# A change to a kernel

A Trainium2 kernel in raw Bass. Each change is traced through the code before it is run; then its result is given, and at the end why.

## The inputs

The reference program's inputs, by name, type and shape:

~~~text
L0_attn_a_h: float32 [8, 512, 128]
L0_attn_a_Wl: float32 [128, 128]
L0_attn_a_Wr: float32 [128, 128]
L0_attn_a_att_l: float32 [1, 16]
L0_attn_a_att_r: float32 [1, 16]
L0_attn_a_Wf: float32 [128, 128]
L0_attn_a_ln_gamma: float32 [128]
L0_attn_a_ln_beta: float32 [128]
L0_attn_b_Wq: float32 [128, 128]
L0_attn_b_Wk: float32 [128, 128]
L0_attn_b_Wv: float32 [128, 128]
L0_attn_b_Wo: float32 [128, 128]
L0_attn_b_bo: float32 [128]
L0_ffn_router_w: float32 [8, 128]
L0_ffn_w1: float32 [8, 128, 512]
L0_ffn_w2: float32 [8, 512, 128]
~~~

## The kernel

This version passes the check below. Parts that the changes do not touch are left out, as marked.

~~~python
from contextlib import ExitStack, contextmanager
import numpy as np
import concourse.bass as bass
from concourse import mybir
P = 128
D = 128
B, N = 8, 512
TILES = B * N // P
GT = N // P
GROUPS = TILES // GT
HA = 8
HDA = D // HA
HB = 16
HDB = D // HB
E = 8
FF = 512
FC = FF // P
TOPK = 2
SLOTS = B * N * TOPK
SGT = 4
SG = SGT * P
SGROUPS = SLOTS // SG
ST = SLOTS // P
EPS = 1e-5
PARTS = 3
KROWS = PARTS * PARTS * HDB
KR1 = KROWS + 1
QUAD = 4
NQUAD = HB // QUAD
STEPS = GT * NQUAD
VW = HDB + 1
NEG = -1.0e30
F32 = mybir.dt.float32
BF16 = mybir.dt.bfloat16
I32 = mybir.dt.int32
ALU = mybir.AluOpType
ACT = mybir.ActivationFunctionType
AX_X = mybir.AxisListType.X
class Chain:
    def __init__(self, eng, sem):
        self.eng, self.sem, self.base, self.n = eng, sem, 0, 0
    def did(self, ins):
        ins.then_inc(self.sem, 1)
        self.n += 1
    def settle(self):
        self.eng.wait_ge(self.sem, self.base + self.n)
    @contextmanager
    def turn(self, i, per):
        start, self.base = self.n, i * per
        yield
        assert self.n - start == per, (self.n - start, per)
        self.n = start
    def after(self, turns, per):
        self.base, self.n = 0, self.n + turns * per
def tables():
    p, t, k = np.arange(P), np.arange(TILES), np.arange(TOPK)
    f = np.float32
    c = {}
    c["ident"] = np.eye(P, dtype=f)
    c["before"] = (p[:, None] < p[None, :]).astype(f)
    c["iota"] = np.tile(np.arange(P, dtype=f), (P, 1))
    c["entry"] = (TOPK * (P * t[None, None, :] + p[:, None, None]) + k[None, :, None]).astype(f).reshape(P, -1)
    c["order"] = np.tile((E - np.arange(E)).astype(f), (P, 1))
    c["head_of"] = (p[:, None] // HDA == np.arange(HA)[None, :]).astype(f)
    c["causal"] = (p[None, :] <= p[:, None]).astype(np.int32)
    c["causal_t"] = (p[:, None] <= p[None, :]).astype(f)
    inv = (f(1.0) / np.power(f(10000.0), np.arange(0, HDB, 2, dtype=f) / f(HDB))).astype(f)
    ang = np.arange(N, dtype=f)[:, None] * inv[None, :]
    ang = np.concatenate([ang, ang], -1).T.astype(f)
    sign = np.where(np.arange(HDB) < HDB // 2, -1.0, 1.0)[:, None]
    cos, sin = np.cos(ang.astype(np.float64)), np.sin(ang.astype(np.float64)) * sign
    for name, s in (("q", HDB ** -0.5), ("k", 1.0)):
        c["cos" + name] = np.repeat(cos * s, HB, 0).astype(f)
        c["sin" + name] = np.repeat(sin * s, HB, 0).astype(f)
    c["mark"] = np.full((1, HB * P), NEG, dtype=f)
    return c
def hybrid_block(nc, a, out):
    with ExitStack() as ctx:
        def sb(name, shape, dt=F32):
            return ctx.enter_context(nc.sbuf_tensor("sb_" + name, shape, dt))
        def sem(name):
            return ctx.enter_context(nc.semaphore(name))
        def sems(name, n):
            return [sem(f"{name}{k}") for k in range(n)]
        def psum(name, cols):
            return ctx.enter_context(nc.psum_tensor(name, [P, cols], F32))
        ps_s = [psum("ps_s0", 1024), psum("ps_s1", 1024)]
        bank = [ps_s[0][:, 0:512], ps_s[0][:, 512:1024], ps_s[1][:, 0:512], ps_s[1][:, 512:1024]]
# ... lines 89 to 91 left out
        C = {k: sb("c_" + k, [P, w]) for k, w in c_shapes.items()}
        causal = sb("causal", [P, P], I32)
        W = {k: sb(k, [P, D]) for k in ("WrT", "WfT", "WqT", "WqrT", "WkT", "WkrT", "WvT", "WoT")}
# ... lines 95 to 116 left out
        HAB = GROUPS * HA
# ... lines 118 to 149 left out
        xg = sb("xg", [P, 4, SGT, D])
        xs = sb("xs", [P, 2, SG])
        hid = sb("hid", [P, FC, SG])
        ys = sb("ys", [P, 4, SGT, D])
        yb = sb("yb", [P, 2, GT, TOPK * D])
        rot = sb("rot", [P, 2, 2, N])
        qk = sb("qk", [P, 2, N])
        part = sb("part", [P, 2, PARTS, N], BF16)
        vE = sb("vE", [P, TILES + 1, HB * VW])
        qb = h[:].rearrange("p t d -> p (t d)").bitcast(BF16).rearrange("p (j c) -> p j c", j=GT)
        kb = sb("kb", [P, GT + 1, HB * P], BF16)
        nm = sb("nm", [P, 2, QUAD])
        pb = xg[:, 0:2]
        pT = xg[:, 2:4].rearrange("p u k q -> p u (k q)")
        pTc = ys[:, 0:2].rearrange("p u k q -> p u (k q)")
        vp = sb("vp", [P, 2, HB * VW])
        vd = sb("vd", [P, 2, HB * VW])
        rden = sb("rden", [P, 2, HB])
        ob = sb("ob", [P, 2, D])
        oT = sb("oT", [P, 2, P])
        markf = sb("markf", [P, 1])
        def dram(name, shape, dt=F32):
            return nc.dram_tensor(name, shape, dt).ap()
# ... lines 173 to 192 left out
        fills = sem("fills")
# ... lines 194 to 235 left out
        mark_ready = sem("mark_ready")
        qk_in = sems("qk_in", GT)
        s_ready = sem("s_ready")
        nm_ready = sem("nm_ready")
        p_ready = sem("p_ready")
        pT_ready = sem("pT_ready")
        pT_copied = sem("pT_copied")
        pTc_ready = sem("pTc_ready")
        vt_ready = sem("vt_ready")
        pv_done = sem("pv_done")
        o_ready = sem("o_ready")
        oT_ready = sem("oT_ready")
        oT_copied = sem("oT_copied")
        wo_done = sem("wo_done")
        out_done = sem("out_done")
        xnT_read = {0: fr_ready, 1: lg_ready[1], 2: v_ready, 3: lg_ready[3]}
        block = ctx.enter_context(nc.Block())
        NCONST = len(C) + 1 + len(W) + 5
        def tile(t):
            return bass.ds(t, 1)
        def flat(ap):
            return ap.rearrange("p a d -> p (a d)")
        @block.sync
        def _(sp):
# ... lines 260 to 263 left out
            for k in C:
                sp.dma_start(C[k][:], a["c_" + k]).then_inc(const_in, 16)
            sp.dma_start(causal[:], a["c_causal"]).then_inc(const_in, 16)
            for k in W:
                sp.dma_start(W[k][:], a[k]).then_inc(const_in, 16)
            sp.dma_start(rwT[:], a["rwT"]).then_inc(const_in, 16)
            sp.dma_start(attr[:], a["attr"]).then_inc(const_in, 16)
            for dst, k in ((gamma, "gamma"), (beta, "beta"), (bo, "bo")):
                sp.dma_start(dst[:], a[k].broadcast_to([P, D])).then_inc(const_in, 16)
            def ffn(r):
                n = r // 2
                sp.sem_inc(xn_saved[r], 2)
                rows = xn_dram[n].rearrange("(t p) d -> p t d", p=P)
                with sp.Fori(0, GROUPS // 2) as i:
                    for u in range(2):
                        g = i * 2 + u
                        sp.wait_ge(xn_ready[r], g + 1)
                        sp.dma_start(rows[:, bass.ds(g * GT, GT), :], xn[:, u]).then_inc(xn_out[r], 16)
                        sp.wait_ge(xn_out[r], g * 16 + 16)
                        sp.sem_inc(xn_saved[r], 1)
                sp.sem_inc(ys_free[r], 4)
                w1r = a["w1"].rearrange("e d f -> d e f")
                w2r = a["w2"].rearrange("e (c f) d -> f e c d", f=P)
                def load_expert(e, u):
                    sp.dma_start(w1b[:, u], flat(w1r[:, tile(e), :])).then_inc(w_in[r][u], 16)
                    sp.dma_start(w2b[:, u], w2r[:, tile(e)].rearrange("f e c d -> f (e c) d")).then_inc(w_in[r][u], 16)
                for u in range(2):
                    load_expert(u, u)
                with sp.Fori(0, SGROUPS // 4) as i:
                    for k in range(4):
                        sp.wait_ge(y_out[r][k], i * (16 * SGT) + 16 * SGT)
                        sp.sem_inc(ys_free[r], 1)
                        if k % 2 == 1:
                            sp.wait_ge(y_ready[r], i * 4 + k + 1)
                            load_expert((i * 2 + 2 + k // 2) % E, k // 2)
                for u in range(2):
                    sp.wait_ge(w_in[r][u], 32 * (E // 2 + 1))
                yr = y_dram[n].rearrange("(t p k) d -> p t (k d)", p=P, k=TOPK)
                with sp.Fori(0, GROUPS // 2) as i:
                    for u in range(2):
                        g = i * 2 + u
                        sp.wait_ge(x_done[r], g + 1)
                        sp.dma_start(yb[:, u], yr[:, bass.ds(g * GT, GT), :]).then_inc(yb_in[r][u], 16)
# ... lines 307 to 317 left out
            def load_qk(g, j):
                t = g * GT + j
                for c in range(PARTS):
                    rows = slice(c * PARTS * HDB, (c + 1) * PARTS * HDB)
                    qsrc = q_dram[:, tile(t)].rearrange("a t d h n -> a (t d) (h n)")
                    ksrc = k_dram[c:c + 1, tile(t)].rearrange("c t d h n -> c (t d) (h n)")
                    sp.dma_start(qb[rows, j], qsrc).then_inc(qk_in[j], 16)
                    sp.dma_start(kb[rows, j + 1], ksrc.broadcast_to([PARTS, HDB, HB * P])).then_inc(qk_in[j], 16)
# ... lines 326 to 339 left out
        def _(pool):
            ch = Chain(pool, pool_chain)
            def hold(s, value):
                pool.wait_ge(s, value)
                pool.sem_inc(spacer["pool"], 1)
# ... lines 345 to 349 left out
            def make_rstd(r):
                pool.wait_ge(stats_done[r], GROUPS)
                pool.tensor_tensor(rstd[:], vareps[:], neghalf[:], ALU.pow).then_inc(rstd_ready[r], 1)
# ... lines 353 to 367 left out
            def ffn(r):
                n = r // 2
                make_rstd(r)
                if r == 1:
                    pool.memset(vE[:], 1.0).then_inc(fills, 1)
                    pool.memset(qb, 1.0).then_inc(fills, 1)
                    pool.memset(kb[:], 0.0).then_inc(fills, 1)
                pool.wait_ge(index_ready[r], 1)
                def columns(G, k):
                    ch.did(pool.tensor_copy(tcol[:, k], token_i[:, bass.ds(G * SGT, SGT)]))
                    ch.did(pool.tensor_copy(ecol[:, k], entry_i[:, bass.ds(G * SGT, SGT)]))
                def gather(k):
                    for j in range(SGT):
                        pool.indirect_dma_start(xg[:, k, j, :], None, xn_dram[n],
                                                bass.IndirectOffsetOnAxis(ap=tcol[:, k, j:j + 1], axis=0))\
                            .then_inc(g_in[r][k], 16)
                def scatter(k):
                    for j in range(SGT):
                        pool.indirect_dma_start(y_dram[n], bass.IndirectOffsetOnAxis(ap=ecol[:, k, j:j + 1], axis=0),
                                                ys[:, k, j, :], None).then_inc(y_out[r][k], 16)
                def settle_hold():
                    ch.settle()
                    pool.sem_inc(spacer["pool"], 1)
                pool.wait_ge(xn_saved[r], GROUPS + 2)
                for k in range(2):
                    columns(k, k)
                ch.settle()
                for k in range(2):
                    gather(k)
                def turn(i, last):
                    for k in range(4):
                        G = i * 4 + k
                        if not (last and k >= 2):
                            k2 = (k + 2) % 4
                            hold(xgT_ready[r], G + 3)
                            hold(ys_free[r], G + 3)
                            columns(G + 2, k2)
                            settle_hold()
                            gather(k2)
                        hold(ys_ready[r], G + 1)
                        scatter(k)
                turns = SGROUPS // 4
                with pool.Fori(0, turns - 1) as i:
                    with ch.turn(i, 8):
                        turn(i, False)
                ch.after(turns - 1, 8)
                turn(turns - 1, True)
                for k in range(4):
                    pool.wait_ge(y_out[r][k], 16 * SGT * turns)
# ... lines 417 to 419 left out
            with pool.Fori(0, GROUPS) as g:
                for m in range(2):
                    pool.wait_ge(part1, g * 2 + m + 1)
                    pool.tensor_tensor(qk[:, m], qk[:, m], part[:, m, 0], ALU.subtract).then_inc(rest1, 1)
                for m in range(2):
                    pool.wait_ge(part2, g * 2 + m + 1)
                    pool.tensor_tensor(part[:, m, 2], qk[:, m], part[:, m, 1], ALU.subtract).then_inc(part3, 1)
            pool.wait_ge(xn_ready[2], GROUPS)
            pool.tensor_tensor(x[:], x[:], bo[:].unsqueeze(1).broadcast_to([P, TILES, D]), ALU.add)\
                .then_inc(bo_added, 1)
            pool.wait_ge(v_copied, GROUPS)
            with pool.Fori(0, GROUPS) as g:
                for s in range(STEPS):
                    j = s // NQUAD
                    if s % NQUAD == 0:
                        hold(pv_done, (g * STEPS + s) - 2 * NQUAD + NQUAD + STEPS)
                        t = g * GT + j
                        pool.tensor_copy(vp[:, j % 2], vE[:, tile(t), :].rearrange("p t c -> p (t c)")).then_inc(vt_ready, 1)
                        pool.tensor_tensor(vd[:, j % 2], vE[:, tile(t + 1), :].rearrange("p t c -> p (t c)"),
                                           vE[:, tile(t), :].rearrange("p t c -> p (t c)"), ALU.subtract)\
                            .then_inc(vt_ready, 1)
                    pool.wait_ge(pT_copied, g * STEPS + s + 1)
                    pool.tensor_tensor(pTc[:, s % 2].rearrange("p (k q) -> p k q", q=P),
                                       pT[:, s % 2].rearrange("p (k q) -> p k q", q=P),
                                       C["causal_t"][:].unsqueeze(1).broadcast_to([P, QUAD, P]), ALU.mult)\
                        .then_inc(pTc_ready, 1)
            ffn(3)
        @block.scalar
        def _(act):
            ch = Chain(act, act_chain)
            def hold(s, value):
                act.wait_ge(s, value)
                act.sem_inc(spacer["act"], 1)
            def copy_xT(r, g, u):
                act.wait_ge(xnT_read[r], g + 1)
                act.wait_ge(xT_ready[r], g + 3)
                act.activation(xnT[:, u], bank[u], ACT.Copy).then_inc(xnT_ready[r], 1)
            with act.Fori(0, GROUPS // 2) as i:
                for u in range(2):
# ... lines 459 to 462 left out
            act.wait_ge(a_pe, 1)
            act.activation(paT[:], bank[5][:, 0:GT * HAB], ACT.Copy).then_inc(a_act, 1)
            act.wait_ge(a_pe, 2)
            act.activation(GT_sb[:], bank[6][:, 0:HAB], ACT.Copy).then_inc(a_act, 1)
            for b in range(2):
                act.wait_ge(a_pe, 4 + b)
                act.activation(fh[:, b * GT:(b + 1) * GT, :].rearrange("p a d -> p (a d)"), bank[b], ACT.Copy)\
                    .then_inc(a_act, 1)
            def ffn(r):
                with act.Fori(0, GROUPS // 2) as i:
                    for u in range(2):
                        copy_xT(r, i * 2 + u, u)
                act.wait_ge(wd_ready[r], 1)
                act.activation(wts[:, 1], wts[:, 1], ACT.Exp).then_inc(we_ready[r], 1)
                with act.Fori(0, SGROUPS) as G:
                    for c in range(FC):
                        act.wait_ge(h_ready[r], G * FC + (c + 1))
                        act.activation(hid[:, c], bank[1 + c], ACT.Gelu).then_inc(gelu_done[r], 1)
            ffn(1)
            act.dma_start(markf[0:1, :], a["c_mark"][:, 0:1]).then_inc(mark_in, 16)
            act.wait_ge(mark_in, 16)
            act.wait_ge(fills, 3)
            act.activation(pT[0:1, 0, :].bitcast(BF16)[:, 0:P], zeros[0:1, 0:P], ACT.Identity, bias=markf[0:1, :])\
                .then_inc(mark_made, 1)
            act.wait_ge(mark_made, 1)
            for hh in range(HB):
                act.dma_start(kb[KROWS:KR1, 0, hh * P:(hh + 1) * P], pT[0:1, 0, :].bitcast(BF16)[:, 0:P]).then_inc(mark_in, 16)
            act.wait_ge(mark_in, 16 * (HB + 1))
            act.sem_inc(mark_ready, 1)
            with act.Fori(0, GROUPS // 2) as i:
                for u in range(2):
# ... lines 494 to 496 left out
                    act.activation(
                        vE[:, bass.ds(g * GT + 1, GT), :].rearrange("p t (h c) -> p (t h) c", c=VW)[:, :, 0:HDB],
                        bank[6 + u].rearrange("p (th c) -> p th c", c=HDB), ACT.Copy).then_inc(v_copied, 1)
                    for m in range(2):
                        act.wait_ge(parts_free, g + 1)
                        act.wait_ge(qk_ready, g * 2 + m + 1)
                        act.activation(part[:, m, 0], qk[:, m], ACT.Copy).then_inc(part1, 1)
                    for m in range(2):
                        act.wait_ge(rest1, g * 2 + m + 1)
                        act.activation(part[:, m, 1], qk[:, m], ACT.Copy).then_inc(part2, 1)
            with act.Fori(0, GROUPS) as g:
                for s in range(STEPS):
                    par = s % 2
                    act.wait_ge(nm_ready, g * STEPS + s + 1)
                    for k in range(QUAD):
                        ins = act.activation(pb[:, par, k, :], ps_s[par][:, 2 * k * P:(2 * k + 1) * P], ACT.Exp,
                                             bias=nm[:, par, k:k + 1])
                    ins.then_inc(p_ready, 1)
                    if s % NQUAD == 2 and s >= NQUAD:
                        j = s // NQUAD - 1
                        act.wait_ge(oT_ready, g * GT + (j + 1))
                        act.activation(oT[:, j % 2], bank[6 + j % 2][:, 256:384], ACT.Copy).then_inc(oT_copied, 1)
                act.wait_ge(oT_ready, g * GT + GT)
                act.activation(oT[:, (GT - 1) % 2], bank[6 + (GT - 1) % 2][:, 256:384], ACT.Copy).then_inc(oT_copied, 1)
            ffn(3)
        @block.vector
        def _(dve):
            chains = iter(dve_chain)
            def new_chain():
                return Chain(dve, next(chains))
            def hold(s, value):
                dve.wait_ge(s, value)
                dve.sem_inc(spacer["dve"], 1)
            def stats(ch, src, g, done):
                for j in range(GT):
                    ch.did(dve.bn_stats(stat6[:, j, :], flat(src[:, tile(g * GT + j), :])))
                ch.settle()
                dve.sem_inc(spacer["dve"], 1)
                for j in range(GT):
                    ch.did(dve.bn_aggr(mv[:, j, :], stat6[:, j, :]))
                ch.settle()
                dve.sem_inc(spacer["dve"], 1)
                ch.did(dve.tensor_copy(mean[:, bass.ds(g * GT, GT)], mv[:, :, 0]))
                dve.tensor_scalar(vareps[:, bass.ds(g * GT, GT)], mv[:, :, 1], EPS, None, ALU.add).then_inc(done, 1)
            def norm(r, extra):
                dve.wait_ge(rstd_ready[r], 1)
                with dve.Fori(0, GROUPS // 2) as i:
                    for u in range(2):
                        g = i * 2 + u
                        dve.wait_ge(xT_ready[r], g + 1)
                        if r != 2:
                            dve.wait_ge(xn_saved[r], g + 1)
                        for j in range(GT):
                            t = g * GT + j
                            ins = dve.tensor_scalar(xn[:, u, j, :], flat(x[:, tile(t), :]), mean[:, tile(t)],
                                                    rstd[:, tile(t)], ALU.subtract, ALU.mult)
                        ins.then_inc(xn_ready[r], 1)
                        if extra:
                            extra(i, g, u)
            dve.wait_ge(consts_made, 5)
            dve.wait_ge(const_in, 16 * NCONST)
            dve.tensor_copy(before_bf[:], C["before"][:]).then_inc(consts_made, 1)
# ... lines 559 to 567 left out
            def leaky_part(i, g, u):
                dve.wait_ge(sr_done, g + 1)
                dve.wait_ge(fr_ready, g + 3)
                dve.tensor_scalar(leaky[:, u], bank[2 + u], 0.01, None, ALU.mult).then_inc(fr_scaled, 1)
                dve.wait_ge(fr_scaled, g + 1)
                dve.tensor_tensor(leaky[:, u], leaky[:, u], bank[2 + u], ALU.max).then_inc(leaky_ready, 1)
# ... lines 574 to 614 left out
            def all_stats(r):
                ch = new_chain()
                with dve.Fori(0, GROUPS) as g:
                    with ch.turn(g, 9):
                        stats(ch, x, g, stats_done[r])
                ch.after(GROUPS, 9)
                ch.settle()
            def bc(ap, n):
                return ap.unsqueeze(2).broadcast_to([P, TILES, n])
            def order():
                return C["order"][:].unsqueeze(1).broadcast_to([P, TILES, E])
            def ffn(r):
                all_stats(r)
                def keep_logits(i, g, u):
                    dve.wait_ge(lg_ready[r], g + 3)
                    dve.tensor_scalar(lg[:, bass.ds(g * GT, GT), :],
                                      bank[2 + u][:, 0:GT * E].rearrange("p (t e) -> p t e", e=E), 1.0, None, ALU.mult)\
                        .then_inc(lg_read[r], 1)
# ... lines 633 to 696 left out
                def copy_x(G, u):
                    dve.wait_ge(xgT_ready[r], G + 5)
                    dve.tensor_copy(xs[:, u], bank[0]).then_inc(xs_ready[r], 1)
                def copy_y(G, k):
                    dve.wait_ge(ys_free[r], G + 1)
                    dve.wait_ge(y_ready[r], G + 1)
                    dve.tensor_copy(ys[:, k].rearrange("p a d -> p (a d)"), bank[5 + k % 2]).then_inc(ys_ready[r], 1)
                copy_x(0, 0)
                def turn(i, last):
                    for k in range(4):
                        G = i * 4 + k
                        if not (last and k == 3):
                            copy_x(G + 1, (k + 1) % 2)
                        copy_y(G, k)
# ... lines 711 to 733 left out
            def rotate(i, g, u):
                for m, (cos, sin) in enumerate((("cosq", "sinq"), ("cosk", "sink"))):
                    for c, tab in enumerate((cos, sin)):
                        dve.wait_ge(proj_ready, g * 4 + 2 * m + c + 1)
                        dve.tensor_tensor(rot[:, m, c], bank[2 + 2 * m + c], C[tab][:], ALU.mult).then_inc(rot_ready, 1)
                for m in range(2):
                    dve.wait_ge(rot_ready, g * 4 + 2 * m + 6)
                    dve.wait_ge(part3, g * 2 + m + 1)
                    dve.tensor_tensor(qk[:, m], rot[:, m, 0], rot[:, m, 1], ALU.add).then_inc(qk_ready, 1)
            dve.sem_inc(rot_ready, 4)
            norm(2, rotate)
            ch = new_chain()
            def softmax(g, s):
                par = s % 2
                hold(s_ready, g * STEPS + s + 1)
                sc = ps_s[par][:].rearrange("p (k w j) -> p k w j", w=2, j=P)
                ch.did(dve.copy_predicated(sc[:, :, 0, :], causal[:].unsqueeze(1).broadcast_to([P, QUAD, P]), sc[:, :, 1, :]))
                ch.settle()
                dve.tensor_reduce(nm[:, par], sc[:, :, 0, :], AX_X, ALU.max, negate=True).then_inc(nm_ready, 1)
            def copy_pT(g, s):
                dve.wait_ge(pT_ready, g * STEPS + s + 1)
                dve.tensor_copy(pT[:, s % 2], bank[4 + s % 2]).then_inc(pT_copied, 1)
            def normalise(g, j):
                o = bank[6 + j % 2][:, 0:HB * VW].rearrange("p (h c) -> p h c", c=VW)
                dve.wait_ge(pv_done, (g * STEPS + (j + 1) * NQUAD) + STEPS)
                ch.did(dve.reciprocal(rden[:, j % 2].unsqueeze(2), o[:, :, HDB:VW]))
                ch.settle()
                dve.tensor_tensor(ob[:, j % 2].rearrange("p (h c) -> p h c", c=HDB), o[:, :, 0:HDB],
                                  rden[:, j % 2].unsqueeze(2).broadcast_to([P, HB, HDB]), ALU.mult).then_inc(o_ready, 1)
            def add_out(g, j):
                t = g * GT + j
                dve.wait_ge(wo_done, t + 1)
                ch.did(dve.tensor_tensor(flat(x[:, tile(t), :]), flat(x[:, tile(t), :]), bank[6 + j % 2][:, 384:512], ALU.add))
            dve.wait_ge(bo_added, 1)
            with dve.Fori(0, GROUPS) as g:
                with ch.turn(g, STEPS + 2 * GT):
                    for s in range(STEPS):
                        softmax(g, s)
                        if s > 0:
                            copy_pT(g, s - 1)
                        if s >= NQUAD and s % NQUAD == 1:
                            normalise(g, s // NQUAD - 1)
                        if s >= NQUAD and s % NQUAD == 3:
                            add_out(g, s // NQUAD - 1)
                    copy_pT(g, STEPS - 1)
                    normalise(g, GT - 1)
                    add_out(g, GT - 1)
            ch.after(GROUPS, STEPS + 2 * GT)
            ch.settle()
            ffn(3)
        @block.tensor
        def _(pe):
# ... lines 786 to 788 left out
            def transposed(r, g, u):
                pe.wait_ge(xn_ready[r], g + 1)
                for j in range(GT):
                    ins = pe.transpose(bank[u][:, j * P:(j + 1) * P], xn[:, u, j, :], ident[:])
                ins.then_inc(xT_ready[r], 1)
                pe.wait_ge(xnT_ready[r], g + 1)
# ... lines 795 to 798 left out
            with pe.Fori(0, GROUPS // 2) as i:
                for u in range(2):
                    g = i * 2 + u
                    transposed(0, g, u)
                    pe.matmul(bank[2 + u], W["WrT"][:], xnT[:, u], start=True, stop=True).then_inc(fr_ready, 1)
                    pe.wait_ge(attb_ready, g + 1)
                    pe.wait_ge(leaky_ready, g + 1)
                    pe.matmul(bank[4][0:HAB, :], attb[:, u], leaky[:, u], start=False, stop=True,
                              skip_group_check=True).then_inc(sr_done, 1)
            pe.wait_ge(a_dve, 2)
            for j in range(GT):
# ... lines 810 to 818 left out
            pe.wait_ge(a_act, 3)
            pe.matmul(bank[7][:, 0:HAB], W["WrT"][:], GT_sb[:], start=True, stop=True).then_inc(a_pe, 1)
            pe.wait_ge(a_dve, 3)
            for b in range(GROUPS):
# ... lines 823 to 826 left out
            def ffn(r):
                pe.sem_inc(xT_ready[r], 2)
                pe.sem_inc(lg_ready[r], 2)
                pe.sem_inc(lg_read[r], 2)
                with pe.Fori(0, GROUPS // 2) as i:
                    for u in range(2):
                        g = i * 2 + u
                        transposed(r, g, u)
                        pe.wait_ge(lg_read[r], g + 1)
                        for j in range(GT):
                            ins = pe.matmul(bank[2 + u][:, j * E:(j + 1) * E], xnT[:, u, j * P:(j + 1) * P], rwT[:],
                                            start=True, stop=True)
                        ins.then_inc(lg_ready[r], 1)
                pe.wait_ge(took_ready[r], 1)
                pe.matmul(bank[4][:, 0:TILES * E], before_bf[:], took[:], start=True, stop=True)
                pe.matmul(bank[5][:, 0:TILES * E], ones_bf[:], took[:], start=True, stop=True).then_inc(rank_ready[r], 1)
                pe.matmul(bank[6][:, 0:ST], zeros[:, 0:P], zeros[:, 0:ST], start=True, stop=True)
                pe.sem_inc(hot_used[r], 2)
                with pe.Fori(0, TILES // 2) as i:
                    for u in range(2):
                        pe.wait_ge(hot_ready[r], i * 2 + u + 1)
                        for c in range(TOPK):
                            ins = pe.matmul(bank[6][:, 0:ST], hot_lo[:, u, c], hot_hi[:, u, c], start=False, stop=True,
                                            skip_group_check=True)
                        ins.then_inc(hot_used[r], 1)
                def turn_tokens(i, k):
                    pe.wait_ge(g_in[r][k], i * (16 * SGT) + 16 * SGT)
                    for j in range(SGT):
                        ins = pe.transpose(bank[0][:, j * P:(j + 1) * P], xg[:, k, j, :], ident[:])
                    ins.then_inc(xgT_ready[r], 1)
                pe.sem_inc(xgT_ready[r], 4)
                turn_tokens(0, 0)
                def turn(i, last):
                    for k in range(4):
                        G, u = i * 4 + k, k // 2
                        if k % 2 == 0:
                            pe.wait_ge(w_in[r][u], i * 32 + 32)
                        pe.wait_ge(xs_ready[r], G + 1)
                        for c in range(FC):
                            pe.matmul(bank[1 + c], w1b[:, u, c * P:(c + 1) * P], xs[:, k % 2], start=True, stop=True)\
                                .then_inc(h_ready[r], 1)
                        if not (last and k == 3):
                            turn_tokens(i + (k + 1) // 4, (k + 1) % 4)
                        for j in range(SGT):
                            for c in range(FC):
                                if j == 0:
                                    pe.wait_ge(gelu_done[r], G * FC + (c + 1))
                                ins = pe.matmul(bank[5 + k % 2][:, j * D:(j + 1) * D], hid[:, c, j * P:(j + 1) * P],
                                                w2b[:, u, c, :], start=(c == 0), stop=(c == FC - 1))
                        ins.then_inc(y_ready[r], 1)
                with pe.Fori(0, SGROUPS // 4 - 1) as i:
                    turn(i, False)
                turn(SGROUPS // 4 - 1, True)
# ... lines 880 to 882 left out
            with pe.Fori(0, GROUPS // 2) as i:
                for u in range(2):
                    g = i * 2 + u
                    transposed(2, g, u)
                    for m, k in enumerate(("WqT", "WqrT", "WkT", "WkrT")):
                        pe.wait_ge(rot_ready, g * 4 + m + 1)
                        pe.matmul(bank[2 + m], W[k][:], xnT[:, u], start=True, stop=True).then_inc(proj_ready, 1)
                    for j in range(GT):
                        ins = pe.matmul(bank[6 + u][:, j * D:(j + 1) * D], xnT[:, u, j * P:(j + 1) * P], W["WvT"][:],
                                        start=True, stop=True)
                    ins.then_inc(v_ready, 1)
            def scores(g, s):
                j, q = divmod(s, NQUAD)
                if q == 0:
                    pe.wait_ge(qk_in[j], g * (16 * 2 * PARTS) + 16 * 2 * PARTS)
                for k in range(QUAD):
                    hc = slice((q * QUAD + k) * P, (q * QUAD + k + 1) * P)
                    ins = pe.matmul(ps_s[s % 2][:, 2 * k * P:(2 * k + 2) * P].rearrange("p (w j) -> p w j", j=P), qb[0:KR1, j, hc], kb[0:KR1, j:j + 2, hc],
                                    start=True, stop=True)
                ins.then_inc(s_ready, 1)
            def turn_weights(g, s):
                pe.wait_ge(p_ready, g * STEPS + s + 1)
                for k in range(QUAD):
                    ins = pe.transpose(bank[4 + s % 2][:, k * P:(k + 1) * P], pb[:, s % 2, k, :], ident[:])
                ins.then_inc(pT_ready, 1)
            def weigh(g, s):
                j, q = divmod(s, NQUAD)
                if q == 0:
                    pe.wait_ge(vt_ready, (g * GT + j) * 2 + 2)
                pe.wait_ge(pTc_ready, g * STEPS + s + 1)
                for k in range(QUAD):
                    hd = q * QUAD + k
                    o = bank[6 + j % 2][:, hd * VW:(hd + 1) * VW]
                    pe.matmul(o, pT[:, s % 2, k * P:(k + 1) * P], vp[:, j % 2, hd * VW:(hd + 1) * VW], start=True, stop=False)
                    ins = pe.matmul(o, pTc[:, s % 2, k * P:(k + 1) * P], vd[:, j % 2, hd * VW:(hd + 1) * VW],
                                    start=False, stop=True)
                ins.then_inc(pv_done, 1)
            def turn_out(g, j):
                pe.wait_ge(o_ready, g * GT + j + 1)
                pe.transpose(bank[6 + j % 2][:, 256:384], ob[:, j % 2], ident[:]).then_inc(oT_ready, 1)
            def project(g, j):
                pe.wait_ge(oT_copied, g * GT + j + 1)
                pe.matmul(bank[6 + j % 2][:, 384:512], oT[:, j % 2], W["WoT"][:], start=True, stop=True).then_inc(wo_done, 1)
            pe.sem_inc(pv_done, STEPS)
            pe.wait_ge(v_copied, GROUPS)
            pe.wait_ge(rot_ready, 4 * GROUPS + 4)
            scores(0, 0)
            def sequence(g, last):
                for s in range(STEPS):
                    if s < STEPS - 1:
                        scores(g, s + 1)
                    elif not last:
                        scores(g + 1, 0)
                    turn_weights(g, s)
                    if s > 0:
                        weigh(g, s - 1)
                    if s >= NQUAD and s % NQUAD == 1:
                        turn_out(g, s // NQUAD - 1)
                    if s >= NQUAD and s % NQUAD == 2:
                        project(g, s // NQUAD - 1)
                weigh(g, STEPS - 1)
                turn_out(g, GT - 1)
                project(g, GT - 1)
            with pe.Fori(0, GROUPS - 1) as g:
                sequence(g, False)
            sequence(GROUPS - 1, True)
            ffn(3)
def kernel(**inputs):
    import concourse.bacc as bacc
    from concourse.bass_utils import run_bass_kernel_spmd
    nc = bacc.Bacc("TRN2", target_bir_lowering=False, num_devices=1)
    i = {k: np.ascontiguousarray(v) for k, v in inputs.items()}
    rows = np.arange(D).reshape(HB, HDB)
    swap = rows.reshape(HB, 2, HDB // 2)[:, ::-1].reshape(HB, HDB).T.reshape(-1)
    rows = rows.T.reshape(-1)
    arrays = {
        "x": i["L0_attn_a_h"].reshape(B * N, D),
        "WrT": i["L0_attn_a_Wr"].T, "WfT": i["L0_attn_a_Wf"].T,
        "WqT": i["L0_attn_b_Wq"][rows].T, "WqrT": i["L0_attn_b_Wq"][swap].T,
        "WkT": i["L0_attn_b_Wk"][rows].T, "WkrT": i["L0_attn_b_Wk"][swap].T,
        "WvT": i["L0_attn_b_Wv"].T, "WoT": i["L0_attn_b_Wo"].T,
        "rwT": i["L0_ffn_router_w"].T,
        "attr": np.tile(i["L0_attn_a_att_r"].reshape(HDA), HA).reshape(D, 1),
        "gamma": i["L0_attn_a_ln_gamma"].reshape(1, D), "beta": i["L0_attn_a_ln_beta"].reshape(1, D),
        "bo": i["L0_attn_b_bo"].reshape(1, D),
        "w1": i["L0_ffn_w1"], "w2": i["L0_ffn_w2"],
    }
    arrays.update({"c_" + k: v for k, v in tables().items()})
    arrays = {"in_" + k: np.ascontiguousarray(v) for k, v in arrays.items()}
    aps = {k[3:]: nc.dram_tensor(k, v.shape, mybir.dt.from_np(v.dtype), kind="ExternalInput").ap()
           for k, v in arrays.items()}
    out = nc.dram_tensor("out_dram", (B * N, D), F32, kind="ExternalOutput").ap()
    hybrid_block(nc, aps, out)
    r = run_bass_kernel_spmd(nc, [arrays], core_ids=[0])
    return r.results[0]["out_dram"].reshape(B, N, D)
~~~

## The check

Each version is built for the chip and then run in the instruction-level simulator with its race detector on. The run must end, and the outputs must be finite and agree with the reference within bounds. A version can fail by a data race, a semaphore race, a deadlock, NaN or inf, wrong values, a read of memory that it has not written, or a refusal by the build. The simulator fills memory that was never written with NaN and refuses most reads of bytes that still belong to an earlier tile.

## Change 1, to the kernel above

~~~diff
--- before.py
+++ after.py
@@ -29,6 +29,8 @@
 NQUAD = HB // QUAD
 STEPS = GT * NQUAD
 VW = HDB + 1
+VC = 32
+LANES = 4
 NEG = -1.0e30
 F32 = mybir.dt.float32
 BF16 = mybir.dt.bfloat16
@@ -52,6 +54,9 @@
         self.n = start
     def after(self, turns, per):
         self.base, self.n = 0, self.n + turns * per
+def step_at(g, s, lag):
+    q, r = divmod(s - lag, STEPS)
+    return g + q, r, not isinstance(g, int) or 0 <= g + q < GROUPS
 def tables():
     p, t, k = np.arange(P), np.arange(TILES), np.arange(TOPK)
     f = np.float32
@@ -152,18 +157,19 @@
         hid = sb("hid", [P, FC, SG])
         ys = sb("ys", [P, 4, SGT, D])
         yb = sb("yb", [P, 2, GT, TOPK * D])
-        rot = sb("rot", [P, 2, 2, N])
+        rot = hid[:].rearrange("p (m c) n -> p m c n", m=2)
         qk = sb("qk", [P, 2, N])
         part = sb("part", [P, 2, PARTS, N], BF16)
         vE = sb("vE", [P, TILES + 1, HB * VW])
         qb = h[:].rearrange("p t d -> p (t d)").bitcast(BF16).rearrange("p (j c) -> p j c", j=GT)
         kb = sb("kb", [P, GT + 1, HB * P], BF16)
         nm = sb("nm", [P, 2, QUAD])
-        pb = xg[:, 0:2]
-        pT = xg[:, 2:4].rearrange("p u k q -> p u (k q)")
-        pTc = ys[:, 0:2].rearrange("p u k q -> p u (k q)")
-        vp = sb("vp", [P, 2, HB * VW])
-        vd = sb("vd", [P, 2, HB * VW])
+        pb = yb[:].rearrange("p u t c -> p (u t c)").rearrange("p (b k j) -> p b k j", b=LANES, j=P)
+        pT = xg[:].rearrange("p u k q -> p u (k q)")
+        pTc = ys[:].rearrange("p u k q -> p u (k q)")
+        vp = sb("vp", [P, 2, HB, VC])
+        vd = sb("vd", [P, 2, HB, VC])
+        oS = sb("oS", [P, 2, NQUAD * P])
         rden = sb("rden", [P, 2, HB])
         ob = sb("ob", [P, 2, D])
         oT = sb("oT", [P, 2, P])
@@ -236,6 +242,8 @@
         mark_ready = sem("mark_ready")
         qk_in = sems("qk_in", GT)
         s_ready = sem("s_ready")
+        merged = sem("merged")
+        rden_ready = sem("rden_ready")
         nm_ready = sem("nm_ready")
         p_ready = sem("p_ready")
         pT_ready = sem("pT_ready")
@@ -243,7 +251,10 @@
         pTc_ready = sem("pTc_ready")
         vt_ready = sem("vt_ready")
         pv_done = sem("pv_done")
+        oS_ready = sem("oS_ready")
+        oq_ready = sem("oq_ready")
         o_ready = sem("o_ready")
+        x_added = sem("x_added")
         oT_ready = sem("oT_ready")
         oT_copied = sem("oT_copied")
         wo_done = sem("wo_done")
@@ -253,6 +264,16 @@
         NCONST = len(C) + 1 + len(W) + 5
         def tile(t):
             return bass.ds(t, 1)
+        TURN_LAG, WEIGH_LAG = 2, 5
+        TAKE_LAG, TURN_RES_LAG, NORM_LAG, OT_LAG, PROJ_LAG, ADD_LAG = 9, 9, 10, 11, 12, 12
+        def slots(eng, slot):
+            for s in range(STEPS):
+                slot(0, s)
+            with eng.Fori(1, GROUPS) as g:
+                for s in range(STEPS):
+                    slot(g, s)
+            for s in range(ADD_LAG + 1):
+                slot(GROUPS, s)
         def flat(ap):
             return ap.rearrange("p a d -> p (a d)")
         @block.sync
@@ -372,6 +393,8 @@
                     pool.memset(vE[:], 1.0).then_inc(fills, 1)
                     pool.memset(qb, 1.0).then_inc(fills, 1)
                     pool.memset(kb[:], 0.0).then_inc(fills, 1)
+                    pool.memset(vp[:], 0.0).then_inc(fills, 1)
+                    pool.memset(vd[:], 0.0).then_inc(fills, 1)
                 pool.wait_ge(index_ready[r], 1)
                 def columns(G, k):
                     ch.did(pool.tensor_copy(tcol[:, k], token_i[:, bass.ds(G * SGT, SGT)]))
@@ -428,19 +451,21 @@
             pool.tensor_tensor(x[:], x[:], bo[:].unsqueeze(1).broadcast_to([P, TILES, D]), ALU.add)\
                 .then_inc(bo_added, 1)
             pool.wait_ge(v_copied, GROUPS)
+            def heads(v):
+                return v.rearrange("p t (h c) -> p (t h) c", c=VW)
+            def values(g, j):
+                t = g * GT + j
+                hold(pv_done, (t + 1) * NQUAD)
+                pool.tensor_copy(vp[:, j % 2, :, 0:VW], heads(vE[:, tile(t), :])).then_inc(vt_ready, 1)
+                pool.tensor_tensor(vd[:, j % 2, :, 0:VW], heads(vE[:, tile(t + 1), :]), heads(vE[:, tile(t), :]),
+                                   ALU.subtract).then_inc(vt_ready, 1)
             with pool.Fori(0, GROUPS) as g:
                 for s in range(STEPS):
-                    j = s // NQUAD
                     if s % NQUAD == 0:
-                        hold(pv_done, (g * STEPS + s) - 2 * NQUAD + NQUAD + STEPS)
-                        t = g * GT + j
-                        pool.tensor_copy(vp[:, j % 2], vE[:, tile(t), :].rearrange("p t c -> p (t c)")).then_inc(vt_ready, 1)
-                        pool.tensor_tensor(vd[:, j % 2], vE[:, tile(t + 1), :].rearrange("p t c -> p (t c)"),
-                                           vE[:, tile(t), :].rearrange("p t c -> p (t c)"), ALU.subtract)\
-                            .then_inc(vt_ready, 1)
+                        values(g, s // NQUAD)
                     pool.wait_ge(pT_copied, g * STEPS + s + 1)
-                    pool.tensor_tensor(pTc[:, s % 2].rearrange("p (k q) -> p k q", q=P),
-                                       pT[:, s % 2].rearrange("p (k q) -> p k q", q=P),
+                    pool.tensor_tensor(pTc[:, s % LANES].rearrange("p (k q) -> p k q", q=P),
+                                       pT[:, s % LANES].rearrange("p (k q) -> p k q", q=P),
                                        C["causal_t"][:].unsqueeze(1).broadcast_to([P, QUAD, P]), ALU.mult)\
                         .then_inc(pTc_ready, 1)
             ffn(3)
@@ -481,7 +506,7 @@
             ffn(1)
             act.dma_start(markf[0:1, :], a["c_mark"][:, 0:1]).then_inc(mark_in, 16)
             act.wait_ge(mark_in, 16)
-            act.wait_ge(fills, 3)
+            act.wait_ge(fills, 5)
             act.activation(pT[0:1, 0, :].bitcast(BF16)[:, 0:P], zeros[0:1, 0:P], ACT.Identity, bias=markf[0:1, :])\
                 .then_inc(mark_made, 1)
             act.wait_ge(mark_made, 1)
@@ -504,20 +529,24 @@
                     for m in range(2):
                         act.wait_ge(rest1, g * 2 + m + 1)
                         act.activation(part[:, m, 1], qk[:, m], ACT.Copy).then_inc(part2, 1)
-            with act.Fori(0, GROUPS) as g:
-                for s in range(STEPS):
-                    par = s % 2
-                    act.wait_ge(nm_ready, g * STEPS + s + 1)
+            def slot(g, s):
+                g0, s0, there = step_at(g, s, 0)
+                if there:
+                    act.wait_ge(nm_ready, g0 * STEPS + s0 + 1)
                     for k in range(QUAD):
-                        ins = act.activation(pb[:, par, k, :], ps_s[par][:, 2 * k * P:(2 * k + 1) * P], ACT.Exp,
-                                             bias=nm[:, par, k:k + 1])
+                        ins = act.activation(pb[:, s0 % LANES, k, :], ps_s[s0 % 2][:, 2 * k * P:(2 * k + 1) * P], ACT.Exp,
+                                             bias=nm[:, s0 % 2, k:k + 1])
                     ins.then_inc(p_ready, 1)
-                    if s % NQUAD == 2 and s >= NQUAD:
-                        j = s // NQUAD - 1
-                        act.wait_ge(oT_ready, g * GT + (j + 1))
-                        act.activation(oT[:, j % 2], bank[6 + j % 2][:, 256:384], ACT.Copy).then_inc(oT_copied, 1)
-                act.wait_ge(oT_ready, g * GT + GT)
-                act.activation(oT[:, (GT - 1) % 2], bank[6 + (GT - 1) % 2][:, 256:384], ACT.Copy).then_inc(oT_copied, 1)
+                g0, s0, there = step_at(g, s, TURN_LAG)
+                if there:
+                    act.wait_ge(pT_ready, g0 * STEPS + s0 + 1)
+                    act.activation(pT[:, s0 % LANES], bank[4 + s0 % 2], ACT.Copy).then_inc(pT_copied, 1)
+                g0, s0, there = step_at(g, s, OT_LAG)
+                if there and s0 % NQUAD == 0:
+                    j = s0 // NQUAD
+                    act.wait_ge(oT_ready, g0 * GT + j + 1)
+                    act.activation(oT[:, j % 2], bank[6 + j % 2][:, 0:P], ACT.Copy).then_inc(oT_copied, 1)
+            slots(act, slot)
             ffn(3)
         @block.vector
         def _(dve):
@@ -742,44 +771,40 @@
                     dve.tensor_tensor(qk[:, m], rot[:, m, 0], rot[:, m, 1], ALU.add).then_inc(qk_ready, 1)
             dve.sem_inc(rot_ready, 4)
             norm(2, rotate)
-            ch = new_chain()
             def softmax(g, s):
                 par = s % 2
                 hold(s_ready, g * STEPS + s + 1)
                 sc = ps_s[par][:].rearrange("p (k w j) -> p k w j", w=2, j=P)
-                ch.did(dve.copy_predicated(sc[:, :, 0, :], causal[:].unsqueeze(1).broadcast_to([P, QUAD, P]), sc[:, :, 1, :]))
-                ch.settle()
+                dve.copy_predicated(sc[:, :, 0, :], causal[:].unsqueeze(1).broadcast_to([P, QUAD, P]), sc[:, :, 1, :])\
+                    .then_inc(merged, 1)
+                dve.wait_ge(merged, g * STEPS + s + 1)
                 dve.tensor_reduce(nm[:, par], sc[:, :, 0, :], AX_X, ALU.max, negate=True).then_inc(nm_ready, 1)
-            def copy_pT(g, s):
-                dve.wait_ge(pT_ready, g * STEPS + s + 1)
-                dve.tensor_copy(pT[:, s % 2], bank[4 + s % 2]).then_inc(pT_copied, 1)
+            def take_out(g, j):
+                dve.wait_ge(pv_done, (g * GT + j + 3) * NQUAD)
+                dve.tensor_copy(oS[:, j % 2], bank[6 + j % 2]).then_inc(oS_ready, 1)
             def normalise(g, j):
-                o = bank[6 + j % 2][:, 0:HB * VW].rearrange("p (h c) -> p h c", c=VW)
-                dve.wait_ge(pv_done, (g * STEPS + (j + 1) * NQUAD) + STEPS)
-                ch.did(dve.reciprocal(rden[:, j % 2].unsqueeze(2), o[:, :, HDB:VW]))
-                ch.settle()
+                o = bank[6 + j % 2].rearrange("p (h c) -> p h c", c=VC)
+                dve.wait_ge(oq_ready, g * GT + j + 1)
+                dve.reciprocal(rden[:, j % 2].unsqueeze(2), o[:, :, HDB:VW]).then_inc(rden_ready, 1)
+                dve.wait_ge(rden_ready, g * GT + j + 1)
                 dve.tensor_tensor(ob[:, j % 2].rearrange("p (h c) -> p h c", c=HDB), o[:, :, 0:HDB],
                                   rden[:, j % 2].unsqueeze(2).broadcast_to([P, HB, HDB]), ALU.mult).then_inc(o_ready, 1)
             def add_out(g, j):
                 t = g * GT + j
                 dve.wait_ge(wo_done, t + 1)
-                ch.did(dve.tensor_tensor(flat(x[:, tile(t), :]), flat(x[:, tile(t), :]), bank[6 + j % 2][:, 384:512], ALU.add))
+                dve.tensor_tensor(flat(x[:, tile(t), :]), flat(x[:, tile(t), :]), bank[6 + j % 2][:, P:2 * P], ALU.add)\
+                    .then_inc(x_added, 1)
+            def slot(g, s):
+                g0, s0, there = step_at(g, s, 0)
+                if there:
+                    softmax(g0, s0)
+                for lag, do in ((TAKE_LAG, take_out), (NORM_LAG, normalise), (ADD_LAG, add_out)):
+                    g0, s0, there = step_at(g, s, lag)
+                    if there and s0 % NQUAD == 0:
+                        do(g0, s0 // NQUAD)
             dve.wait_ge(bo_added, 1)
-            with dve.Fori(0, GROUPS) as g:
-                with ch.turn(g, STEPS + 2 * GT):
-                    for s in range(STEPS):
-                        softmax(g, s)
-                        if s > 0:
-                            copy_pT(g, s - 1)
-                        if s >= NQUAD and s % NQUAD == 1:
-                            normalise(g, s // NQUAD - 1)
-                        if s >= NQUAD and s % NQUAD == 3:
-                            add_out(g, s // NQUAD - 1)
-                    copy_pT(g, STEPS - 1)
-                    normalise(g, GT - 1)
-                    add_out(g, GT - 1)
-            ch.after(GROUPS, STEPS + 2 * GT)
-            ch.settle()
+            slots(dve, slot)
+            dve.wait_ge(x_added, TILES + 2)
             ffn(3)
         @block.tensor
         def _(pe):
@@ -895,57 +920,57 @@
                 j, q = divmod(s, NQUAD)
                 if q == 0:
                     pe.wait_ge(qk_in[j], g * (16 * 2 * PARTS) + 16 * 2 * PARTS)
+                if not isinstance(g, int) or g * STEPS + s >= 2:
+                    pe.wait_ge(p_ready, g * STEPS + (s - 1))
                 for k in range(QUAD):
                     hc = slice((q * QUAD + k) * P, (q * QUAD + k + 1) * P)
-                    ins = pe.matmul(ps_s[s % 2][:, 2 * k * P:(2 * k + 2) * P].rearrange("p (w j) -> p w j", j=P), qb[0:KR1, j, hc], kb[0:KR1, j:j + 2, hc],
-                                    start=True, stop=True)
+                    ins = pe.matmul(ps_s[s % 2][:, 2 * k * P:(2 * k + 2) * P].rearrange("p (w j) -> p w j", j=P),
+                                    qb[0:KR1, j, hc], kb[0:KR1, j:j + 2, hc], start=True, stop=True)
                 ins.then_inc(s_ready, 1)
             def turn_weights(g, s):
+                if not isinstance(g, int) or g * STEPS + s >= 2:
+                    pe.wait_ge(pT_copied, g * STEPS + (s - 1))
                 pe.wait_ge(p_ready, g * STEPS + s + 1)
                 for k in range(QUAD):
-                    ins = pe.transpose(bank[4 + s % 2][:, k * P:(k + 1) * P], pb[:, s % 2, k, :], ident[:])
+                    ins = pe.transpose(bank[4 + s % 2][:, k * P:(k + 1) * P], pb[:, s % LANES, k, :], ident[:])
                 ins.then_inc(pT_ready, 1)
             def weigh(g, s):
                 j, q = divmod(s, NQUAD)
                 if q == 0:
                     pe.wait_ge(vt_ready, (g * GT + j) * 2 + 2)
+                    pe.wait_ge(x_added, g * GT + j + 1)
                 pe.wait_ge(pTc_ready, g * STEPS + s + 1)
-                for k in range(QUAD):
-                    hd = q * QUAD + k
-                    o = bank[6 + j % 2][:, hd * VW:(hd + 1) * VW]
-                    pe.matmul(o, pT[:, s % 2, k * P:(k + 1) * P], vp[:, j % 2, hd * VW:(hd + 1) * VW], start=True, stop=False)
-                    ins = pe.matmul(o, pTc[:, s % 2, k * P:(k + 1) * P], vd[:, j % 2, hd * VW:(hd + 1) * VW],
-                                    start=False, stop=True)
+                for share, v in ((pT, vp), (pTc, vd)):
+                    for k in range(QUAD):
+                        ins = pe.matmul(bank[6 + j % 2][k * VC:(k + 1) * VC, q * P:(q + 1) * P],
+                                        v[:, j % 2, q * QUAD + k, :], share[:, s % LANES, k * P:(k + 1) * P],
+                                        start=share is pT, stop=share is pTc, tile_position=(0, k * VC))
                 ins.then_inc(pv_done, 1)
+            def turn_results(g, j):
+                pe.wait_ge(oS_ready, g * GT + j + 1)
+                for q in range(NQUAD):
+                    ins = pe.transpose(bank[6 + j % 2][:, q * P:(q + 1) * P], oS[:, j % 2, q * P:(q + 1) * P], ident[:])
+                ins.then_inc(oq_ready, 1)
             def turn_out(g, j):
                 pe.wait_ge(o_ready, g * GT + j + 1)
-                pe.transpose(bank[6 + j % 2][:, 256:384], ob[:, j % 2], ident[:]).then_inc(oT_ready, 1)
+                pe.transpose(bank[6 + j % 2][:, 0:P], ob[:, j % 2], ident[:]).then_inc(oT_ready, 1)
             def project(g, j):
                 pe.wait_ge(oT_copied, g * GT + j + 1)
-                pe.matmul(bank[6 + j % 2][:, 384:512], oT[:, j % 2], W["WoT"][:], start=True, stop=True).then_inc(wo_done, 1)
-            pe.sem_inc(pv_done, STEPS)
+                pe.matmul(bank[6 + j % 2][:, P:2 * P], oT[:, j % 2], W["WoT"][:], start=True, stop=True).then_inc(wo_done, 1)
+            pe.sem_inc(pv_done, 2 * NQUAD)
+            pe.sem_inc(x_added, 2)
             pe.wait_ge(v_copied, GROUPS)
             pe.wait_ge(rot_ready, 4 * GROUPS + 4)
-            scores(0, 0)
-            def sequence(g, last):
-                for s in range(STEPS):
-                    if s < STEPS - 1:
-                        scores(g, s + 1)
-                    elif not last:
-                        scores(g + 1, 0)
-                    turn_weights(g, s)
-                    if s > 0:
-                        weigh(g, s - 1)
-                    if s >= NQUAD and s % NQUAD == 1:
-                        turn_out(g, s // NQUAD - 1)
-                    if s >= NQUAD and s % NQUAD == 2:
-                        project(g, s // NQUAD - 1)
-                weigh(g, STEPS - 1)
-                turn_out(g, GT - 1)
-                project(g, GT - 1)
-            with pe.Fori(0, GROUPS - 1) as g:
-                sequence(g, False)
-            sequence(GROUPS - 1, True)
+            def slot(g, s):
+                for lag, do in ((0, scores), (TURN_LAG, turn_weights), (WEIGH_LAG, weigh)):
+                    g0, s0, there = step_at(g, s, lag)
+                    if there:
+                        do(g0, s0)
+                for lag, do in ((TURN_RES_LAG, turn_results), (OT_LAG, turn_out), (PROJ_LAG, project)):
+                    g0, s0, there = step_at(g, s, lag)
+                    if there and s0 % NQUAD == 0:
+                        do(g0, s0 // NQUAD)
+            slots(pe, slot)
             ffn(3)
 def kernel(**inputs):
     import concourse.bacc as bacc
~~~

### Trace

1. Hunks in order.
   - Constants VC=32 and LANES=4; helper `step_at`.
   - `rot` becomes a view of `hid`. `pb` is a view of `yb`; `pT` and `pTc` cover all of `xg` and `ys`, 4 lanes each. `vp`/`vd` are padded to 32 columns per head; `oS` is new.
   - New semaphores: merged, rden_ready, oS_ready, oq_ready, x_added. Lags and `slots` are added.
   - Pool: two more memsets on `fills`, `values`, 4 lanes of `pTc`.
   - Scalar: `fills` wait 5; it now copies `pT` from banks 4/5, and `oT` from columns 0:128.
   - Vector: chains replaced by semaphores; `take_out` added.
   - PE: waits in `scores`/`turn_weights`, transposed `weigh` on column tiles, `turn_results`, new initial increments.

2. Space per partition. `rot` frees 2·2·512·4 = 8192 B. `vp` and `vd` each grow from 1152 to 4096 B (+5888 together), and `oS` adds 4096 B. The net is +1792 B. View sizes: `yb` has 2·4·256 = 2048 floats and `pb` 4·4·128 = 2048; `hid` is 4·512 and `rot` 2·2·512. All match.

3. Do the slots cover every step once? GROUPS=8, STEPS=16. With g=0, `step_at` gives group −1 for s<lag, which is skipped. With g a register, `there` is true and group g−1≥0. With g=8 and s 0..12, s<lag maps to group 7, and s≥lag gives 8, which is skipped. The last `add_out` (lag 12) comes at s=8, s0=12, j=3. Complete; `tile(t)` stays in 0..31.

4. Are the views free of their former users?
   - The mark write goes to `pT[0:1, 0, :]`, now `xg[:,0]`. Scalar has finished its last Gelu (G=31), whose h_ready comes after every `turn_tokens` on PE, and the Trainium skill's TensorE page has MATMULs completing in program order. The mark DMAs are waited by `act.wait_ge(mark_in, 16 * (HB + 1))` before the lanes are used.
   - `rot` over `hid`: the vector writes wait proj_ready, from PE after ffn(1)'s reads of `hid`. ffn(3)'s Gelu comes much later, after Scalar waited qk_ready.
   - `yb`: the combining reader is left out (partly left out: ffn). A Vector reader precedes nm_ready by its own order, a Pool reader through bo_added, so the first `pb` write is ordered either way. SP's reload follows the ffn(3) y_out waits.
   - `ys`: Pool waits all y_out in ffn(1) before writing `pTc`.

5. Who writes columns 9..31 of `vp`/`vd`? The two memsets cover the whole tensors. Pool later writes only 0:VW, after part1 waits that follow Scalar's `act.wait_ge(fills, 5)`. Hence the memsets have landed, across Q7 cores too. PE reads after vt_ready. No NaN reaches the padding.

6. pv_done starts at 8. Tile t is complete at 8+4(t+1) = 4(t+3), and `take_out` waits `(g * GT + j + 3) * NQUAD`. `values(t)` waits 4(t+1), which is tile t−2 complete: t=0 needs 4 (have 8), t=2 needs 12 (tile 0 done), t=31 needs 128 (tile 29 done). The count closes. Any use of pv_done in the left-out SP lines cannot be judged.

7. Score banks. `scores(s)` overwrites `ps_s[s%2]` after p_ready s−1, meaning exp of s−2 has finished. At g=1, s=0 the value is 15, step 14. `nm[par]` is rewritten only after s_ready(s), which follows that same wait. copy_predicated to reduce is fenced by `dve.wait_ge(merged, ...)`.

8. Lanes. `pb[s%4]` is rewritten after nm_ready(s), hence after scores(s) in PE slot s; turn_weights(s−4) was in slot s−2. `pT[s%4]` is rewritten after pT_ready(s), PE slot s+2; weigh(s−4) was in slot s+1 and had waited for Pool's read through pTc_ready. `pTc[s%4]` follows pT_copied(s), later still. Banks 4/5: turn_weights(s) waits pT_copied s−1, the copy of s−2. Closed.

9. Banks 6/7 for tile t. Weigh runs in slots 4t+5..4t+8. The vector copy into `oS` follows pv_done; `turn_results` writes after oS_ready; `normalise` reads after oq_ready; `turn_out` writes 0:128 after o_ready; Scalar reads after oT_ready; `project` writes 128:256 after oT_copied; `add_out` reads after wo_done. Tile t+2 waits x_added ≥ t+3, which with the initial 2 means tile t added. No two engines overlap in the bank. `oS`, `ob`, `oT` and `rden` repeat every two tiles behind these handshakes.

10. Can weigh(t) deadlock on x_added? It is in PE slot 4t+5 and needs add_out(t−2), Vector slot 4t+4, which needs project(t−2) in PE slot 4t+4, oT copy in Scalar slot 4t+3, turn_out in PE slot 4t+3, normalise in Vector slot 4t+2, and take_out plus turn_results in slot 4t+1. Vector's softmax(4t+1) is fed by `scores`, first in that PE slot. Scalar's pT copy for s−2 in slot s needs PE slot s, which needs only p_ready(s−2). Pool's `values(t)` needs PE slot 4t, whose pTc inputs are older. No cycle.

11. Is the accumulation sound? Four groups are open in one bank, at partitions 0, 32, 64 and 96. The skill's PSUM page makes the cleared zone bank × quadrant, with groups in different quadrants independent. Within a quadrant, q's pair finishes before q+1's start, and old data keeps its value. The tile (0, 32k) matches output start 32k; lhsT is [128,32], rhs [128,128], output [32,128]. The skill does not say that fp32 bars column tiling.

12. Values. Column q·128 of `oS` holds rows 32k+c; transposed, the column is 128q+32k+c = 32·(4q+k)+c, as `"p (h c)"` with c=32 reads it. Column 8 is the denominator: `vp` has 1 there and `vd` 0. All 128×512 words are written before the copy. The `oT`/`project` columns agree with their readers.

13. Semaphore mixing on x_added: PE's `sem_inc(x_added, 2)` precedes its waits, and Vector's increments follow wo_done from later PE work. The final wait 34 = 32+2 is exact and orders `x` before ffn(3)'s stats. ffn(3)'s bank reuse on PE follows p_ready, pTc_ready and Vector results.

14. No fault emerged. The riskiest new access is the weigh into banks 6/7 in four quadrants after the add read; it is closed by `pe.wait_ge(x_added, g * GT + j + 1)` and the quadrant rule. What remains is how the builder treats `tile_position` and the left-out SP waits. The forecast is that the version passes.

Verdict before the run: it passes the check (chance of passing: 84 in 100).

### Result

The version passed the check.

## Why change 1 passed

A near version failed with a data race:

~~~text
PsumBankConflict: PSUM bank conflict (core 0): DVE READ(ps_s0) and the earlier PE WRITE(ps_s0) both use PSUM bank 0, partitions 0-31, and nothing orders them: the earlier instruction is PE instruction #715 and engine DVE is only synchronized with PE instructions through #709.
Prior Instruction I-4867 :  PE Matmult out=[dt.float32@ps_s0_set+256:[[1024, 128], [1, 256]]] in=[dt.bfloat16@sb_kb_set+1152:[[10240, 73], [2048, 2], [1, 128]], dt.bfloat16@sb_h_set+1152:[[8192, 73], [1, 128]]] start_tensor_calc=True stop_tensor_calc=True tile_size=(128, 128) tile_position=(0, 0) 
[cut]
~~~

From that version to this one:

~~~diff
--- before.py
+++ after.py
@@ -165,5 +165,5 @@
         kb = sb("kb", [P, GT + 1, HB * P], BF16)
         nm = sb("nm", [P, 2, QUAD])
-        pb = yb[:].rearrange("p u t c -> p u (t c)")[:, :, 0:QUAD * P].rearrange("p u (k j) -> p u k j", j=P)
+        pb = yb[:].rearrange("p u t c -> p (u t c)").rearrange("p (b k j) -> p b k j", b=LANES, j=P)
         pT = xg[:].rearrange("p u k q -> p u (k q)")
         pTc = ys[:].rearrange("p u k q -> p u (k q)")
@@ -535,5 +535,5 @@
                     act.wait_ge(nm_ready, g0 * STEPS + s0 + 1)
                     for k in range(QUAD):
-                        ins = act.activation(pb[:, s0 % 2, k, :], ps_s[s0 % 2][:, 2 * k * P:(2 * k + 1) * P], ACT.Exp,
+                        ins = act.activation(pb[:, s0 % LANES, k, :], ps_s[s0 % 2][:, 2 * k * P:(2 * k + 1) * P], ACT.Exp,
                                              bias=nm[:, s0 % 2, k:k + 1])
                     ins.then_inc(p_ready, 1)
@@ -921,4 +921,6 @@
                 if q == 0:
                     pe.wait_ge(qk_in[j], g * (16 * 2 * PARTS) + 16 * 2 * PARTS)
+                if not isinstance(g, int) or g * STEPS + s >= 2:
+                    pe.wait_ge(p_ready, g * STEPS + (s - 1))
                 for k in range(QUAD):
                     hc = slice((q * QUAD + k) * P, (q * QUAD + k + 1) * P)
@@ -927,7 +929,9 @@
                 ins.then_inc(s_ready, 1)
             def turn_weights(g, s):
+                if not isinstance(g, int) or g * STEPS + s >= 2:
+                    pe.wait_ge(pT_copied, g * STEPS + (s - 1))
                 pe.wait_ge(p_ready, g * STEPS + s + 1)
                 for k in range(QUAD):
-                    ins = pe.transpose(bank[4 + s % 2][:, k * P:(k + 1) * P], pb[:, s % 2, k, :], ident[:])
+                    ins = pe.transpose(bank[4 + s % 2][:, k * P:(k + 1) * P], pb[:, s % LANES, k, :], ident[:])
                 ins.then_inc(pT_ready, 1)
             def weigh(g, s):
~~~

The easiest break is the reuse of the two score tensors. Before the change, `turn_weights(g, s)` came just before the `scores` of two steps later, so its `pe.wait_ge(p_ready, g * STEPS + s + 1)` also guarded the overwrite. With `TURN_LAG` 2, PE slot s issues `scores(s)` before `turn_weights(s-2)`. The last p_ready wait behind it covers only step s-3, while `ps_s[s % 2]` still holds step s-2.

The added `pe.wait_ge(p_ready, g * STEPS + (s - 1))` restores the order. The Exp of step s-2 has read the scores, and it followed nm_ready, hence the vector merge and reduce.

The near version lacks that wait. Its message gives offset 1152 = 9·128 in both operands, so head 9, j = 0, q = 2, k = 1: `scores` of step 2, writing ps_s0 at column 256. If ids run one per matmul, #709 is the last matmul of step 0 and #715 the second of step 2. The vector reader is cut from the message; it is likely step 0's `copy_predicated` or `tensor_reduce`.

The message states the rule: two engines on one bank and partitions with nothing ordering them. The Trainium skill's PSUM page says such a pair raises PSUM_COLLISION on trn2 when the two access the bank at the same time; that version on a chip is not run.

The trace in hindsight. The forecast was right. Step 7 decided it: it counts the new p_ready wait as covering the Exp of step s-2, the order whose absence the near run reports. Step 14 ranked the banks 6/7 writes as riskiest, but step 7 had already closed the real place.

Step 10 is false in "which needs only p_ready(s−2)": `turn_weights` for step s-2 also waits pT_copied ≥ s-3, met by the copy of step s-4 in Scalar slot s-2, and `scores` waits qk_in when q is 0. Its no-cycle result stands.

Step 4 misnumbers the last Gelu: `SGROUPS` is 8192 / 512 = 16, so it is G=15, not 31. Its ordering argument is unaffected.

Step 4 (readers of `yb`) and step 6 (SP use of pv_done) rested partly on left-out lines. Step 11 left fp32 column tiling open; the build and simulator accept it, which settles nothing about the chip.

To carry over. When a software pipeline's lag moves a consumer's wait behind the next producer on the same engine, recount which step the last wait before each PSUM overwrite really covers.
